# A change to a kernel

A Trainium2 kernel in raw Bass. Each change is traced through the code before it is run; then its result is given, and at the end why.

## The inputs

From the reference program:

~~~python
kernel_name = 'mk_gnn_preln_d4_gnn_r8_937a58'
~~~

The reference program's inputs, by name, type and shape:

~~~text
x: float32 [6250, 128]
src: int32 [100000]
dst: int32 [100000]
edge_attr_3: float32 [100000, 3]
edge_attr_50: float32 [100000, 50]
edge_attr_64: float32 [100000, 64]
edge_weight: float32 [100000]
L0_gnn_W_lin: float32 [128, 128]
L0_gnn_b_lin: float32 [128]
L0_gnn_W_att: float32 [256, 4]
L0_gnn_b_att: float32 [4]
L1_gnn_Wdesc: float32 [128, 64]
L1_gnn_Wi: float32 [128, 128]
L1_gnn_bi: float32 [128]
L1_gnn_Wj: float32 [128, 128]
L1_gnn_bj: float32 [128]
L1_gnn_Wri1: float32 [3, 128, 128]
L1_gnn_bri1: float32 [3, 128]
L1_gnn_Wri2: float32 [3, 128, 128]
L1_gnn_bri2: float32 [3, 128]
L1_gnn_Wd: float32 [128, 128]
L1_gnn_bd: float32 [128]
L1_gnn_u: float32 [128]
L1_gnn_Wra1: float32 [2, 128, 128]
L1_gnn_bra1: float32 [2, 128]
L1_gnn_Wra2: float32 [2, 128, 128]
L1_gnn_bra2: float32 [2, 128]
L2_gnn_msg_w: float32 [256, 128]
L2_gnn_msg_b: float32 [128]
L2_gnn_msg_g: float32 [128]
L2_gnn_msg_beta: float32 [128]
L2_gnn_upd_w: float32 [256, 128]
L2_gnn_upd_b: float32 [128]
L2_gnn_upd_g: float32 [128]
L2_gnn_upd_beta: float32 [128]
L2_gnn_gate_w: float32 [128, 1]
L2_gnn_gate_b: float32 [1]
L3_gnn_mlp_w1: float32 [128, 50]
L3_gnn_mlp_b1: float32 [128]
L3_gnn_mlp_w2: float32 [128, 128]
L3_gnn_mlp_b2: float32 [128]
L3_gnn_lin1_w: float32 [128, 128]
L3_gnn_lin2_w: float32 [128, 128]
L3_gnn_lin2_b: float32 [128]
~~~

## The kernel

This version passes the check below. Parts that the changes do not touch are left out, as marked.

~~~python
from contextlib import ExitStack
import concourse.bass as bass
from concourse import mybir
ALU = mybir.AluOpType
ACT = mybir.ActivationFunctionType
F32 = mybir.dt.float32
BF16 = mybir.dt.bfloat16
F16 = mybir.dt.float16
I32 = mybir.dt.int32
AX = mybir.AxisListType.X
P = 128
N = 6250
# ... lines 13 to 16 left out
T = 784
EP = T * P
PAD_KEY = NP - 1
SLOTS = T + NB - 1
G = 4
STEPS = SLOTS // G
TSTEPS = T // G
# ... lines 24 to 37 left out
AW = H + 1
# ... lines 39 to 53 left out
BANK = 512
# ... lines 55 to 61 left out
        self.i, self.half, self.par, self.fourth, self.quad, self.ring = i, half, par, fourth, quad, ring
# ... lines 63 to 71 left out
    def wait(self, back=0):
# ... lines 73 to 77 left out
def run_steps(eng, chain, stages, n, unroll=2):
    lag = max(t[1] for t in stages)
    total = max(t[1] + (t[3] if len(t) > 3 else n) for t in stages)
    first = max(lag + 2, 2)
    while unroll and (n - first) % unroll:
        first += 1
    def one(r, k=None):
        for t in stages:
            c, size = r - t[1], (t[2] if len(t) > 2 else 1)
            if c % size or (k is None and not 0 <= c < (t[3] if len(t) > 3 else n)):
                continue
            steps = []
            for i in range(c, c + size):
                if k is None:
                    steps.append(Step(i, i // 2, i % 2, i // 4, i % 4, i % RING, i // RING))
                else:
                    steps.append(Step(unroll * k + i, (unroll // 2) * k + i // 2, i % 2, (unroll // 4) * k + i // 4,
                                      i % 4, i % RING, (unroll // RING) * k + i // RING))
            t[0](steps if size > 1 else steps[0])
    if not unroll or n < first + 2 * unroll:
        for r in range(total):
            one(r)
        return
    for r in range(first):
        one(r)
    rounds = (n - first) // unroll
    for u in range(unroll):
        before = chain.done
        one(first + u)
        chain.per = chain.per + chain.done - before if u else chain.done - before
    first += unroll
    with eng.Fori(0, rounds - 1) as k:
        chain.loop = k
        start = chain.done
        for u in range(unroll):
            one(first + u, k)
        assert chain.done - start == chain.per
    chain.loop = None
    chain.done = start + chain.per * (rounds - 1)
    for r in range(n, total):
        one(r)
def wait_step(eng, sem, st, back=0):
# ... lines 120 to 123 left out
def wait_tiles(eng, sem, st):
    eng.wait_ge(sem, min(st.i + 1, TSTEPS) if isinstance(st.i, int) else st.i + 1)
# ... lines 126 to 141 left out
def dram(kn, name, shape, dt=F32):
    return kn.nc.dram_tensor(name, shape, dt, kind="Internal").ap()
def phase(kn, name, build, psums=(), sbufs=(), sems=(), pairs=()):
    nc = kn.nc
    with ExitStack() as ctx:
        res, used = {}, []
        for n, shape, dt in psums:
            res[n] = ctx.enter_context(nc.psum_tensor(f"{name}_{n}", shape, dt))
        for n, shape, dt in sbufs:
            res[n] = ctx.enter_context(nc.sbuf_tensor(f"{name}_{n}", shape, dt))
        for n in sems:
            res[n] = nc.alloc_semaphore(f"{name}_{n}")
            used.append(res[n])
        for n in pairs:
            res[n] = [nc.alloc_semaphore(f"{name}_{n}{j}") for j in range(2)]
            used += res[n]
        bodies = build(res)
        own = {n: nc.alloc_semaphore(f"{name}_{n}_own") for n in bodies}
        used += list(own.values())
        with nc.Block() as block:
            for eng_name, body in bodies.items():
                def run(eng, body=body, sem=own[eng_name]):
                    body(eng, Chain(eng, sem))
                {"sync": block.sync, "tensor": block.tensor, "vector": block.vector,
                 "scalar": block.scalar, "gpsimd": block.gpsimd}[eng_name](run)
        nc.clear_and_free_semaphores(used)
        nc.all_engine_barrier()
def setup(kn, ctx):
    nc = kn.nc
    def sb(name, shape, dt=F32):
        return ctx.enter_context(nc.sbuf_tensor(name, shape, dt))
    kn.X = sb("x_nodes", [P, NB, H])
    kn.ident = sb("ident", [P, P])
    kn.identb = sb("identb", [P, P], BF16)
    kn.ones = sb("ones", [P, P])
    kn.iota = sb("iota", [P, P])
    kn.iotab = sb("iotab", [P, P], BF16)
    kn.pcol = sb("pcol", [P, 1])
    kn.zero1 = sb("zero1", [P, 1])
    kn.half1 = sb("half1", [P, 1])
    kn.cap1 = sb("cap1", [P, 1])
    kn.eps1 = sb("eps1", [P, 1])
    kn.hp1 = sb("half_pi", [P, 1])
    kn.softcols = sb("softcols", [P, 2])
    kn.start = sb("start", [P, 2, NB])
    kn.count = sb("count", [P, 2, NB])
    kn.slot_reg = sb("slot_reg", [P, SLOTS], I32)
    kn.kept_reg = sb("kept_reg", [P, SLOTS], I32)
    kn.cols = sb("columns", [P, 4, SLOTS])
    kn.local = kn.cols[:, :, :].rearrange("p (q c) s -> p q c s", c=2)[:, :, 1, :]
    kn.wt = kn.cols[:, 0, :]
    kn.src_of = kn.cols[:, 2, :].bitcast(I32)
    kn.W = sb("k_weights", [P, len(MATS), H])
    kn.V = sb("k_vectors", [P, len(VECS)])
    kn.R = sb("k_rows", [P, len(ROWS), H])
    kn.tab0 = sb("table", [P, NB * TW])
    kn.TB = kn.tab0[:, 0:NB * H].rearrange("p (b h) -> p b h", h=H)
    kn.sjt = sb("sj_parts", [P, 3, HEADS, NB], BF16)
    kn.node_ld = nc.alloc_semaphore("node_ld")
    kn.low_st = nc.alloc_semaphore("low_st")
    kn.first_sent = nc.alloc_semaphore("first_sent")
    kn.cut = sb("k_cut", [P, SLOTS])
    kn.first = kn.cut[:, 0:8 * NB].rearrange("p (b k) -> p b k", k=8)
    kn.first_at = sb("first_at", [P, NB], I32)
def node_buffers(kn, ctx):
    def sb(name, shape, dt=F32):
        return ctx.enter_context(kn.nc.sbuf_tensor(name, shape, dt))
    kn.dst_of = sb("k_dst_of", [P, T], I32)
    kn.both = sb("both", [P, 2 * NB * AW])
    kn.sums0 = kn.both[:, 0:NB * AW]
    kn.Hn = kn.sums0[:, 0:NB * H].rearrange("p (b h) -> p b h", h=H)
    kn.odd = kn.both[:, NB * AW:]
    kn.AC = kn.odd[:, 0:NB * H].rearrange("p (b h) -> p b h", h=H)
    kn.gate = sb("gate", [P, NB])
def flat(kn, t):
    return t[:, :, :].rearrange("p b h -> p (b h)")
def constants(kn):
    def sb(name, shape, dt):
        return kn.keys_ctx.enter_context(kn.nc.sbuf_tensor(name, shape, dt))
    ins = kn.ins
    kn.lo_rows = dram(kn, "lo_rows", (2, EP), F16)
    kn.before = sb("before", [P, P], F32)
    kn.beforeh, kn.penh, kn.identh, kn.onesh, kn.iotah = (
        sb(n, [P, P], F16) for n in ("beforeh", "penh", "identh", "onesh", "iotah"))
    kn.twiceh = sb("twiceh", [P, P], F16)
    kn.tile_counts = sb("tile_counts", [P, GT * NB], F32)
    kn.tile_base = sb("tile_base", [P, 2, GT * NB], F16)
    kn.kin = sb("kin", [P, 2, T], I32)
    kn.klh = sb("klh", [P, 2, T], F16)
    kn.khh = sb("khh", [P, 2, T], F16)
    kn.klf = sb("klf", [P, T], F32)
    kn.linb = sb("linb", [P, 2, T], F16)
    def build(r):
# ... lines 235 to 240 left out
        def vector(e, ch):
# ... lines 242 to 253 left out
            ch(e.tensor_copy(kn.identb[:, :], kn.ident[:, :]))
# ... lines 255 to 270 left out
        def sync(e, ch):
# ... lines 272 to 278 left out
            for n, t in ((kn.W, ins["mats"]), (kn.V, ins["vecs"])):
                e.dma_start(n[tuple([slice(None)] * len(t.shape))], t).then_inc(kn.node_ld, 16)
            e.dma_start(kn.R[:, :, :].rearrange("p r h -> p (r h)"),
                        ins["rows"].to_broadcast([P, len(ROWS) * H])).then_inc(kn.node_ld, 16)
# ... lines 283 to 286 left out
    phase(kn, "const", build, sbufs=[("ii", [P, P], I32), ("ip", [P, 1], I32), ("lin", [P, 2, T], I32),
                                     ("a", [P, 2, T], I32), ("b", [P, 2, T], I32), ("c", [P, 2, T], I32)],
          sems=["ready", "pad", "ld", "lo"])
def spread_low(kn, e, out, steps, i):
    return e.tensor_tensor(out, kn.klh[:, 1, None, i * GT:(i + 1) * GT].to_broadcast([P, P, GT]), steps[:, :, :], ALU.is_equal)
def spread_high(kn, e, out, steps, i):
    return e.tensor_tensor(out, kn.khh[:, :, None, i * GT:(i + 1) * GT].to_broadcast([P, 2, NB, GT]),
                           steps[:, None, 0:NB, :].to_broadcast([P, 2, NB, GT]), ALU.is_equal)
def both_hot(kn, e, out, i):
    return e.tensor_tensor(out, kn.khh[:, :, bass.ds(i * GT, GT)].unsqueeze(3).to_broadcast([P, 2, GT, NB]),
                           kn.iotah[:, None, None, 0:NB].to_broadcast([P, 2, GT, NB]), ALU.is_equal)
# ... lines 298 to 304 left out
def front(kn):
# ... lines 306 to 309 left out
    kn.firsts = dram(kn, "firsts", (EP, 8))
    def build(r):
        def vector(e, ch):
            e.memset(r["zero"][:, :], 0.0).then_inc(r["zero_ok"], 1)
            ch(e.tensor_copy(r["steps"][:, :, :], kn.iotah[:, :].unsqueeze(2).to_broadcast([P, P, GT])))
# ... lines 315 to 390 left out
        def tensor(e, ch):
            for i in range(total):
# ... lines 393 to 418 left out
                if i < n:
                    e.wait_ge(r["hot"], i + 1)
                    for j in range(GT):
                        e.matmul(r["hs"][:, 0:NB], r["los"][:, i % 3, :, j], r["hi"][:, i % 3, 1, :, j],
                                 start=(i == 0 and j == 0), stop=(i == n - 1 and j == GT - 1), skip_group_check=True)
                    e.matmul(r["hd"][:, 0:GT * NB], r["to_row"][:, P - i:2 * P - i], r["hi"][:, i % 3, 0, :, :].rearrange("p b t -> p (b t)"),
                             start=(i == 0), stop=(i == n - 1), skip_group_check=True).then_inc(r["pe"], 1)
# ... lines 426 to 449 left out
    phase(kn, "front", build, psums=[(m, [P, BANK], F32) for m in ("hs", "hd", "pA", "pB")],
# ... lines 451 to 457 left out
def offsets(kn):
    half = SLOTS // 2
    nt = -(-T // P)
    def build(r):
        def tensor(e, ch):
            e.matmul(r["small"][:, 0:NB], kn.before[:, :], kn.count[:, 1, :], start=True, stop=True)
            e.matmul(r["small"][:, NB:2 * NB], kn.ones[:, :], kn.count[:, 1, :], start=True, stop=True,
                     skip_group_check=True)
            e.wait_ge(r["grouped"], 1)
            e.matmul(r["small"][:, 2 * NB:3 * NB], kn.before[:, :], r["group"][:, :], start=True, stop=True,
                     skip_group_check=True)
            e.matmul(r["small"][:, 3 * NB:4 * NB], kn.ones[:, :], r["group"][:, :], start=True, stop=True,
                     skip_group_check=True).then_inc(r["sums"], 1)
# ... lines 471 to 546 left out
    phase(kn, "offsets", build, psums=[("small", [P, 512], F32), ("tiles", [P, 2, 2, 512], F32)],
# ... lines 548 to 553 left out
def sort(kn):
# ... lines 555 to 557 left out
    kn.by_src_rec = dram(kn, "src_records", (EP, P))
    def bank(st, u):
        return ((1, 2, 0, 2) if st.par else (0, 1, 2, 0))[u]
    def build(r):
        def sync(e, ch):
            def load_rows(st):
                wait_step(e, r["turned"], st, 2)
                for q in range(2):
                    e.dma_start(r["rows"][:, st.par, q, :],
                                kn.lo_rows[q:q + 1, bass.ds(st.i * (GT * P), GT * P)].to_broadcast([P, GT * P])
# ... lines 568 to 574 left out
            run_steps(e, ch, [(load_rows, 0), (load_records, 1)], n, 0)
        def vector(e, ch):
            e.memset(r["rec"][:, :, :, :], 0.0).then_inc(r["cleared"], 1)
            e.tensor_copy(r["upto"][:, 3, GT - 1, :], kn.start[:, 1, :]).then_inc(r["bumped"], 1)
            def bump(st):
# ... lines 580 to 582 left out
                e.tensor_tensor(r["upto"][:, st.quad, :, :],
                                r["prefix"][:, 0:GT * NB].rearrange("p (t b) -> p t b", b=NB),
                                r["upto"][:, (st.quad + 3) % 4, GT - 1:GT, :].to_broadcast([P, GT, NB]), ALU.add
# ... lines 586 to 594 left out
            def score(st, u):
                e.wait_ge(r["looked"], st.i * 4 + (u + 1))
                e.tensor_tensor(r["prod"][:, 2 * u:2 * u + 2, :, :],
                                r["sj"][:, bank(st, u), 0:2 * wide].rearrange("p (t k b) -> p t k b", t=2, k=HEADS),
                                r["ohhi"][:, st.quad, 0, 2 * u:2 * u + 2, :].unsqueeze(2).to_broadcast([P, 2, HEADS, NB]),
                                ALU.mult).then_inc(r["scored"], 1)
            def place(st):
                wait_step(e, r["ranked"], st)
                wait_step(e, r["placed"], st, 1)
                e.tensor_tensor(r["pick"][:, 1, :, :], r["rank"][:, 0:GT * NB].rearrange("p (t b) -> p t b", b=NB),
# ... lines 605 to 607 left out
                e.tensor_tensor(r["pick"][:, 0, :, :], r["drank"][:, 0:GT * NB].rearrange("p (t b) -> p t b", b=NB),
# ... lines 609 to 612 left out
                ch(e.tensor_reduce(r["pos"][:, st.par, :], r["pick"][:, 1, :, :], AX, ALU.add))
                wait_quad(e, r, "rec_ld", st, 1)
                wait_step(e, r["dtaken"], st)
                ch(e.tensor_reduce(r["rec"][:, st.quad, :, W_POS], r["pick"][:, 0, :, :], AX, ALU.add))
# ... lines 617 to 626 left out
            run_steps(e, ch, [(bump, 2), (place, 3), (hot, 0), (finish, 3)], n, 0)
        def scalar(e, ch):
# ... lines 629 to 650 left out
            run_steps(e, ch, [(wide_hot, 1), (low, 0), (keys, 2), (mask, 1)], n, 0)
            ch.wait()
        def tensor(e, ch):
            def prefix(st):
# ... lines 655 to 658 left out
                for j in range(GT):
                    ins = e.matmul(r["prefix"][:, j * NB:GT * NB].rearrange("p (t b) -> p t b", b=NB),
                                   r["ohlo"][:, st.par, j, :],
                                   r["ohhi"][:, st.quad, 1, j:j + 1, :].to_broadcast([P, GT - j, NB]),
                                   start=(j == 0), stop=(j == GT - 1), skip_group_check=True)
                ins.then_inc(r["prefixed"], 1)
            def same(st):
                wait_step(e, r["turned"], st)
                wait_step(e, r["masked"], st, 1)
                for h in range(2):
                    e.matmul(r["same"][:, h, :, :], kn.identh[:, :], kn.penh[:, None, :].to_broadcast([P, 4, P]),
                             start=True, stop=False, skip_group_check=True)
                    for j in range(4):
                        t = r["ohTs"][:, st.quad, (4 * h + j) * P:(4 * h + j + 1) * P]
                        ins = e.matmul(r["same"][:, h, j, :], t, t, start=False, stop=(j == 3), skip_group_check=True)
                ins.then_inc(r["same_done"], 1)
            def rank(st):
# ... lines 676 to 679 left out
                for j in range(GT):
                    out, at = r["rank"][:, j * NB:(j + 1) * NB], slice(j * P, (j + 1) * P)
                    upto = r["upto"][:, st.quad, j - 1, :] if j else r["upto"][:, (st.quad + 3) % 4, GT - 1, :]
                    e.matmul(out, r["ohTf"][:, st.par, at], upto, start=True, stop=False, skip_group_check=True)
                    ins = e.matmul(out, r["mask"][:, st.par, j, :], r["ohhi"][:, st.quad, 1, j, :],
                                   start=False, stop=True, skip_group_check=True)
                ins.then_inc(r["ranked"], 1)
            def drank(st):
# ... lines 688 to 690 left out
                e.matmul(out, kn.beforeh[:, :], r["ohhi"][:, st.quad, 0, :, :].rearrange("p t b -> p (t b)"),
                         start=True, stop=False, skip_group_check=True)
                for k, t in enumerate((kn.twiceh, kn.identh)):
                    ins = e.matmul(out, t[:, bass.ds(st.i, 1)].to_broadcast([P, P]), kn.tile_base[:, k, :],
                                   start=False, stop=(k == 1), skip_group_check=True)
                ins.then_inc(r["dranked"], 1)
            def look(st, u):
# ... lines 698 to 700 left out
                for i in range(2):
                    t = r["ohTd"][:, st.quad, (2 * u + i) * P:(2 * u + i + 1) * P]
                    for part in range(3):
                        ins = e.matmul(r["sj"][:, bank(st, u), i * wide:(i + 1) * wide], t,
                                       kn.sjt[:, part, :, :].rearrange("p k b -> p (k b)"), start=(part == 0),
                                       stop=(part == 2), skip_group_check=True)
# ... lines 707 to 713 left out
            run_steps(e, ch, [(prefix, 1), (same, 1), (late, 3), (rank, 2), (drank, 2), (early, 2)], n, 0)
        def gpsimd(e, ch):
# ... lines 716 to 724 left out
            run_steps(e, ch, [(send, 0)], n, 0)
# ... lines 726 to 729 left out
    phase(kn, "sort", build, psums=[("same", [P, 2, 4, P], F32), ("prefix", [P, BANK], F32),
                                    ("rank", [P, BANK], F32), ("drank", [P, BANK], F32),
                                    ("sj", [P, 3, BANK], F32)],
               sbufs=[("rows", [P, 2, 2, GT * P], F16), ("rec", [P, 4, GT, P], F32), ("ohlo", [P, 2, GT, P], F16),
                      ("ohhi", [P, 4, 2, GT, NB], F16), ("ohTs", [P, 4, GT * P], F16), ("ohTd", [P, 4, GT * P], BF16),
                      ("ohTf", [P, 2, GT * P], F32), ("dist", [P, GT, P], F16), ("mask", [P, 2, GT, P], F16), ("pick", [P, 2, GT, NB], F32),
# ... lines 736 to 740 left out
def mat(kn, name, rows=P):
# ... lines 742 to 749 left out
def slot_values(kn, e, regs, st, which, first=0):
    e.load(regs, kn.slot_reg[which:which + 1, bass.ds(st.i * G + first * G, G)])
    return [e.snap(g, min_val=0, max_val=(T if which % 64 == 0 else NB) - 1) for g in regs]
def add_stages(kn, e, ch, r, q, lag, into):
# ... lines 754 to 770 left out
    return [(stage(j), lag, 1, STEPS) for j in range(G)]
def hot_stages(kn, e, ch, r, q, lag, back, ring, scale=None):
# ... lines 773 to 787 left out
    return [(stage(j), lag, 1, STEPS) for j in range(G)]
# ... lines 789 to 791 left out
def l0_segments(kn):
    kn.run_ml = dram(kn, "run_ml", (EP, 2 * HEADS))
# ... lines 794 to 800 left out
    both = hl.rearrange("p (c k) -> p c k", k=2 * HEADS)
    piece = T // PIECES
    def build(r):
# ... lines 804 to 822 left out
        def vector(e, ch):
# ... lines 824 to 842 left out
            ch(e.tensor_scalar(r["through"][:, :], r["any"][:, :].to_broadcast([P, HEADS]), -1.0, 1.0, ALU.mult, ALU.add))
# ... lines 844 to 865 left out
            ch(e.tensor_scalar(r["ends"][:, 0:HEADS], r["any"][:, :].to_broadcast([P, HEADS]), NEG, None, ALU.mult))
# ... lines 867 to 905 left out
    phase(kn, "l0g", build, psums=[(n, [P, BANK], F32) for n in ("pa", "pb", "pc")],
# ... lines 907 to 912 left out
def l0_messages(kn):
    kn.by_dst = dram(kn, "dst_rows", (EP + SPARE * P, DROW))
# ... lines 915 to 920 left out
    def build(r):
        def sync(e, ch):
# ... lines 923 to 926 left out
            ready = [(c + 1) * part // G for c in range(7)] + [STEPS]
# ... lines 928 to 930 left out
        def vector(e, ch):
# ... lines 932 to 981 left out
            def msg_b(st):
# ... lines 983 to 985 left out
                ch(e.tensor_tensor(r["out"][:, st.quad, :, 0:H].rearrange("p j (k c) -> p j k c", k=HEADS),
                                   r["hs"][:, st.quad, :, 0:H].rearrange("p j (k c) -> p j k c", k=HEADS),
                                   a.unsqueeze(3).to_broadcast([P, G, HEADS, H // HEADS]), ALU.mult))
# ... lines 989 to 1006 left out
            run_steps(e, ch, [(alpha_a, 6), (msg_a, 7), (local_a, 1), (alpha_b, 6), (msg_b, 7), (alpha_c, 6),
                              (local_b, 1), (msg_c, 7), (table, 3)], STEPS, 0)
            e.wait_ge(r["msg_ok"], STEPS)
# ... lines 1010 to 1014 left out
        def tensor(e, ch):
            def turn(st):
                wait_step(e, r["hot"], st)
                wait_step(e, r["ohT_ok"], st, 2)
                for j in range(G):
                    ins = e.transpose(r["pT"][:, st.par, j, :], r["oh"][:, st.quad, j, :], kn.identb[:, :])
                ins.then_inc(r["turned"], 1)
            def pick(st):
                blocks = slot_values(kn, e, kn.slot_regs["tensor"], st, 96)
                if isinstance(st.i, int) and st.i == 0:
                    e.wait_ge(r["table_ok"], 1)
                wait_step(e, r["ohT_ok"], st)
                wait_step(e, r["rows_ok"], st, 2)
                for j in range(G):
# ... lines 1029 to 1035 stand in the diff
                e.activation(r["a"][:, st.quad, :, :], r["a"][:, st.quad, :, :], ACT.Exp).then_inc(r["exp_ok"], 1)
            def rows(st):
                wait_step(e, r["picked"], st)
                wait_step(e, r["msg_ok"], st, 4)
                e.activation(r["hs"][:, st.quad, :, :], r["pX"][:, st.par, :, 0:TW], ACT.Copy).then_inc(r["rows_ok"], 1)
            def copy(st):
                wait_step(e, r["turned"], st)
                wait_step(e, r["picked"], st, 4)
                e.activation(r["ohT"][:, st.quad, :, :], r["pT"][:, st.par, 0:G, :], ACT.Copy).then_inc(r["ohT_ok"], 1)
            def meta(st):
                tiles = slot_values(kn, e, kn.slot_regs["scalar"], st, 64)
                wait_step(e, r["loaded"], st)
# ... lines 1048 to 1051 left out
            run_steps(e, ch, [(meta, 0), (exp, 5), (rows, 3), (copy, 1)], STEPS, 0)
        def gpsimd(e, ch):
# ... lines 1054 to 1056 left out
                e.indirect_dma_start(r["ml"][:, b, :], None, kn.run_ml[:, :],
                                     bass.IndirectOffsetOnAxis(ap=r["at"][:, b:b + 1], axis=0), bounds_check=EP - 1
                                     ).then_inc(r["got"], 16)
            def send(st):
                wait_step(e, r["msg_ok"], st)
                take_waits(e, kn.tally)
                for j in range(G):
                    e.indirect_dma_start(kn.by_dst[:, :],
                                         bass.IndirectOffsetOnAxis(ap=r["idx"][:, st.quad, j:j + 1], axis=0),
                                         r["out"][:, st.quad, j, :], None).then_inc(r[f"sent{st.quad}"], 16)
            run_steps(e, ch, [(send, 0)], STEPS, 0)
# ... lines 1068 to 1074 stand in the diff
                      ("f", [P, NB], F32), ("at", [P, NB], I32), ("l", [P, NB, HEADS], F32),
                      ("ml", [P, NB, 2 * HEADS], F32), ("meta", [P, RING, G, META], F32), ("turns", [32, SLOTS], I32)],
               sems=["at_ok", "got", "table_ok", "spare", "hot", "turned", "ohT_ok", "picked", "rows_ok", "a_ok", "exp_ok", "msg_ok",
                     "loaded", "meta_ok"] + [f"ld{c}" for c in range(8)] + [f"sent{j}" for j in range(4)])
def l0_sums(kn):
    by_tile = kn.by_dst[0:EP, :].rearrange("(t p) c -> p t c", p=P)
    def sums(r, st, j):
        return r["pR"][:, st.quad, j // 2, (j % 2) * 256:(j % 2) * 256 + AW]
    def kept(kn, e, name, st):
        regs = kn.slot_regs[name]
        e.load(regs, kn.kept_reg[0:1, bass.ds(st.i * G, G)])
# ... lines 1086 to 1088 left out
    def build(r):
        def sync(e, ch):
# ... lines 1091 to 1095 left out
            run_steps(e, ch, [(load, 0)], TSTEPS, 0)
        def gpsimd(e, ch):
            def take(st):
                at = kept(kn, e, "gpsimd", st)
                if not isinstance(st.i, int) or st.i < TSTEPS:
# ... lines 1101 to 1107 left out
            run_steps(e, ch, [(take, 1, 1, STEPS)], TSTEPS, 0)
            e.wait_ge(r["taken"], STEPS)
            ch(e.tensor_copy(kn.src_of, kn.cols[:, 2, :]))
            ch.wait()
        def vector(e, ch):
# ... lines 1113 to 1121 left out
            def accumulate(e, st, j):
                acc = (kn.odd if j % 2 else kn.sums0)[:, bass.ds(blocks[j] * AW, AW)]
                return e.tensor_tensor(acc, acc, sums(r, st, j), ALU.add)
            def add(st):
# ... lines 1126 to 1133 left out
                if not (isinstance(st.i, int) and st.i == STEPS - 1):
# ... lines 1135 to 1142 left out
            run_steps(e, ch, [(add, 5, 1, STEPS), (hot, 2, 1, STEPS), (add_rest, 5, 1, STEPS)], TSTEPS, 0)
            ch.wait()
            e.wait_ge(r["added"], STEPS)
        def scalar(e, ch):
# ... lines 1147 to 1155 left out
            run_steps(e, ch, [(hot, 2, 1, STEPS)], TSTEPS, 0)
            ch.wait()
        def tensor(e, ch):
# ... lines 1159 to 1167 left out
            run_steps(e, ch, [(add, 3, 1, STEPS)], TSTEPS, 0)
        return dict(sync=sync, gpsimd=gpsimd, vector=vector, scalar=scalar, tensor=tensor)
    phase(kn, "l0m", build, psums=[("pR", [P, 4, 2, BANK], F32)],
               sbufs=[("rows", [P, KEPT0 * G * DROW], F32), ("oh", [P, 3, G, P], F32)],
               sems=["taken", "hot", "hot_rest", "summed", "added"] + [f"ld{j}" for j in range(RING)])
def gather_rows(kn, e, r, table, width, columns, used, ring=4, steps=STEPS):
# ... lines 1174 to 1188 left out
def soft_layers(kn, name, layers, columns=()):
# ... lines 1190 to 1196 left out
    def build(r):
# ... lines 1198 to 1208 left out
        def tensor(e, ch):
            e.wait_ge(r["made"], 1)
            for i in products:
# ... lines 1212 to 1220 left out
                if lay.w == "turn":
# ... lines 1222 to 1230 left out
        def vector(e, ch):
# ... lines 1232 to 1238 left out
            for i in range(n + 2):
                lay, c = layers[min(i, n - 1) // NW], i % NW
                if i < n and lay.into is not None:
                    e.wait_ge(r["product"], upto(products, i))
                    state = wide(kn, lay.into, c)
                    if lay.w == "turn":
# ... lines 1245 to 1284 left out
                    ch.until(done[i - 1])
                    e.activation(part(i - 1), part(i - 1), ACT.Ln, bias=kn.half1[:, 0:1], scale=0.5
                                 ).then_inc(r["logged"], 1)
                if i < len(softs):
                    if lay.into is not None:
                        ch.until(clamped)
                        ch(e.activation(part(i), part(i), ACT.Exp, bias=kn.cap1[:, 0:1], scale=-1.0))
                    else:
                        e.wait_ge(r["clamped"], upto(clamps, i))
                        ch(e.activation(part(i), part(i), ACT.Exp))
                    done[i] = ch.done
        return dict(tensor=tensor, vector=vector, scalar=scalar)
# ... lines 1297 to 1302 stand in the diff
        wait_step(e, used, st, 4)
        e.dma_start(r["rec"][:, st.quad, :, 0:width], rows[:, bass.ds(st.i * G, G), column:column + width]
                    ).then_inc(r[f"ld{st.quad}"], 16)
    return load
def kept_tile(r, at):
    return r["prod"][:, bass.ds(at * P, P)]
def kept_step(r, st):
    return r["prod"][:, bass.ds((st.i % KEEP) * (G * P), G * P)]
def kept_values(kn, e, st):
    regs = kn.slot_regs["tensor"]
    e.load(regs, kn.kept_reg[64:65, bass.ds(st.i * G, G)])
    return [e.snap(g, min_val=0, max_val=KEEP * G - 1) for g in regs]
def l1_edges(kn):
    def build(r):
# ... lines 1317 to 1324 left out
        def sync(e, ch):
            run_steps(e, ch, [(load_records(kn, e, r, C64, A64, r["rec_turned"]), 0)], TSTEPS, 0)
        def gpsimd(e, ch):
            gather_rows(kn, e, r, kn.l1_rows, H, kn.dst_of, r["prod_ok"], RING, TSTEPS)
        def tensor(e, ch):
            def turn_rec(st):
# ... lines 1331 to 1333 left out
                for u in range(2):
                    ins = e.transpose(r["pD"][:, st.par, u * P:(u + 1) * P],
                                      r["rec"][:, st.quad, 2 * u:2 * u + 2, :].rearrange("p q c -> p (q c)"), kn.ident[:, :])
                ins.then_inc(r["rec_turned"], 1)
            def mults(st):
# ... lines 1339 to 1343 left out
                        at = slice(q * A64, (q + 1) * A64)
                        ins = e.matmul(r["pG"][:, st.par, q, u * P:(u + 1) * P], r["dT"][at, st.par, u, :], w[at, :],
                                       start=True, stop=True)
                        if u:
                            ins.then_inc(r["g_done"], 1)
            def add(st):
                kept = kept_values(kn, e, st)
                wait_step(e, r["hot"], st)
                wait_tiles(e, r["prod_ok"], st)
                wait_step(e, r["added"], st, 2)
                for j in range(G):
# ... lines 1355 to 1361 stand in the diff
                if not isinstance(st.i, int) or st.i > 1:
                    e.wait_ge(r["g_done"], st.i * 2 - 2)
                e.activation(r["dT"][:, st.par, :, :].rearrange("p u c -> p (u c)"), r["pD"][:, st.par, 0:2 * P], ACT.Copy
                             ).then_inc(r["dT_ok"], 1)
            run_steps(e, ch, [(copy_rec, 0)], TSTEPS, 0)
        def vector(e, ch):
            def prod(st):
                e.wait_ge(r["g_done"], st.i * 2 + 2)
                e.wait_ge(r[f"got{st.ring}"], st.eighth * (16 * G) + 16 * G)
                wait_step(e, r["summed"], st, 4)
                e.tensor_tensor(kept_step(r, st).rearrange("p (u q c) -> p q u c", u=2, q=2),
# ... lines 1373 to 1377 left out
            run_steps(e, ch, in_turn(add_stages(kn, e, ch, r, 1, 6, kn.MT), hot_stages(kn, e, ch, r, 1, 4, 2, 2))
                      + [(prod, 4)], TSTEPS, 0)
            e.wait_ge(r["added"], STEPS)
        return dict(sync=sync, tensor=tensor, scalar=scalar, vector=vector, gpsimd=gpsimd)
    phase(kn, "l1e", build, psums=[("pD", [P, 2, BANK], F32), ("pG", [P, 2, 2, BANK], F32),
# ... lines 1383 to 1386 left out
def l1_layers(kn):
    ln2 = [(f"bri1_{k}", 1.0, -LN2) for k in range(3)] + [(f"bra1_{k}", 1.0, -LN2) for k in range(2)]
    shifted = [("bd", 1.0, -LN2), ("bd", -1.0, CAP), ("bd", 1.0, "bra2_0")]
    lay = [Layer(kn.MT, w="turn", src=kn.MT, into=kn.AC, y=kn.AC)]
    for k in range(3):
        lay.append(Layer(kn.TB, w=f"Wri1_{k}", src=kn.MT, bias=f"bri1_{k}", less=k))
        lay.append(Layer(kn.MT, w=f"Wri2_{k}", src=kn.TB, into=kn.AC, plus=f"bri2_{k}", y=kn.AC))
    lay.append(Layer(kn.TB, w="Wd", src=kn.MT, into=kn.Hn, scale="u", y=kn.Hn, less=5, cap=6))
    lay.append(Layer(kn.MT, w="Wra1_0", src=kn.TB, bias="bra1_0", less=3))
    lay.append(Layer(kn.TB, w="Wra2_0", src=kn.MT, into=kn.Hn, plus=7, y=kn.Hn))
    lay.append(Layer(kn.MT, w="Wra1_1", src=kn.TB, bias="bra1_1", less=4))
# ... lines 1398 to 1447 left out
def l1_nodes(kn):
    kn.dst_local = dram(kn, "dst_local", (SLOTS * P,), BF16)
    kn.l1_rows = dram(kn, "l1_rows", (NP, H))
    even = kn.sums0[:, :].rearrange("p (b w) -> p b w", w=AW)
    odd = kn.odd[:, :].rearrange("p (b w) -> p b w", w=AW)
    own = kn.tab0[:, :].rearrange("p (b w) -> p b w", w=TW)
    left = SLOTS - 6 * P
    def build(r):
# ... lines 1456 to 1461 left out
        def pick(name, k):
            return r[name][:, k % 2, :]
        def parted(name, k):
            return pick(name, k).rearrange("p (h c) -> p h c", h=2)
        def blocks(name, k):
            return pick(name, k).rearrange("p (j c) -> p j c", c=P)
        def gpsimd(e, ch):
            e.wait_ge(r["none_ok"], 1)
            for k in range(GROUPS):
                t, acc, o = group(own[:, :, 0:H], k), group(even[:, :, 0:H], k), group(odd[:, :, 0:H], k)
                ch(e.tensor_tensor(t, t, r["none"][:, GROUPS * k:GROUPS * (k + 1)].unsqueeze(2).to_broadcast([P, GROUPS, H]),
# ... lines 1473 to 1483 left out
        def tensor(e, ch):
# ... lines 1485 to 1489 left out
            def product_i(k):
# ... lines 1491 to 1493 left out
                for h in range(2):
                    ins = e.matmul(r["pI"][:, k % 2, h, 0:SEC], mat(kn, "Wi"), pick("s", k)[:, h * SEC:(h + 1) * SEC],
                                   start=True, stop=True)
                ins.then_inc(r["prod_i"], 1)
            def turn(k):
                for q in halves(k):
# ... lines 1500 to 1503 left out
                    for j, b in enumerate(members(q)):
                        ins = e.transpose(four(r["pT"], q)[:, j, :], kn.Hn[:, b, :], kn.ident[:, :])
# ... lines 1506 to 1516 left out
            for i in range(GROUPS + 2):
                if i > 1:
                    product_i(i - 2)
                if i < GROUPS:
                    turn(i)
                if i > 1:
                    product_j(i - 2)
        def vector(e, ch):
            ch(e.tensor_tensor(kn.count[:, 0, :], even[:, :, H], odd[:, :, H], ALU.add))
# ... lines 1526 to 1538 left out
            def add(k):
                e.wait_ge(r["summed"], k + 1)
                x = group(kn.X, k)
                e.tensor_tensor(x, x, group(even[:, :, 0:H], k), ALU.add).then_inc(r["added"], 1)
# ... lines 1543 to 1563 left out
            def add_j(k):
                for q in halves(k):
                    e.wait_ge(r["prod_j"], q + 1)
                    n = len(members(q))
                    e.tensor_tensor(few_blocks(kn.TB, q), four(r["pJ"], q),
                                    row(kn, "bj").unsqueeze(1).to_broadcast([P, n, H]), ALU.add).then_inc(r["added_j"], 1)
# ... lines 1570 to 1598 left out
        def scalar(e, ch):
# ... lines 1600 to 1609 left out
            def copy(k):
                for q in halves(k):
                    e.wait_ge(r["turned"], q + 1)
                    e.activation(few_blocks(kn.Hn, q), four(r["pT"], q), ACT.Copy).then_inc(r["copied"], 1)
            def cap(k):
                if k > 1:
                    e.wait_ge(r["maxed"], k - 1)
                for q in halves(k):
                    m = members(q)
                    e.activation(blocks("part", k)[:, m[0] - GROUPS * k:m[-1] + 1 - GROUPS * k, :], four(r["pT"], q), ACT.Relu,
# ... lines 1620 to 1626 left out
            def both_exp(k):
                for n in ("i", "j"):
                    e.wait_ge(r[f"clamped_{n}"], k + 1)
                    ch(e.activation(pick(f"part_{n}", k), pick(f"part_{n}", k), ACT.Exp))
            def both_log(k):
                for back, n in ((1, "i"), (0, "j")):
                    ch.wait(back)
                    e.activation(pick(f"part_{n}", k), pick(f"part_{n}", k), ACT.Ln, bias=kn.half1[:, 0:1], scale=0.5
                                 ).then_inc(r[f"logged_{n}"], 1)
            for i in range(GROUPS + 3):
# ... lines 1637 to 1641 left out
                if 0 < i <= GROUPS:
                    e.wait_ge(r["capped1"], 2 * i)
                    ch(e.activation(pick("part", i - 1), pick("part", i - 1), ACT.Exp, bias=kn.cap1[:, 0:1], scale=-1.0))
# ... lines 1645 to 1647 left out
                if 0 < i <= GROUPS:
                    ch.until(exped)
                    e.activation(pick("part", i - 1), pick("part", i - 1), ACT.Ln, bias=kn.half1[:, 0:1], scale=0.5
# ... lines 1651 to 1666 left out
    phase(kn, "l1n", build, psums=[("pT", [P, 2, BANK], F32), ("pI", [P, 2, 2, BANK], F32), ("pJ", [P, 2, BANK], F32)],
# ... lines 1668 to 1673 left out
def l2_nodes(kn):
    kn.l2_rows = dram(kn, "l2_rows", (NP, H))
    w = MATS.index("msg_top")
    w3 = kn.W[:, w:w + 3, :].rearrange("p m h -> p (m h)")
    def build(r):
        def tensor(e, ch):
# ... lines 1680 to 1685 left out
            def turn_out(q):
# ... lines 1687 to 1689 left out
                for j, b in enumerate(members(q)):
                    ins = e.transpose(four(r["pT"], q)[:, j, :], kn.Hn[:, b, :], kn.ident[:, :])
# ... lines 1692 to 1709 left out
        def vector(e, ch):
            e.memset(kn.AC[:, :, :], 0.0).then_inc(r["cleared"], 1)
            for k in range(GROUPS + 1):
# ... lines 1713 to 1718 left out
                if k:
                    x, h = group(kn.X, k - 1), group(kn.Hn, k - 1)
                    e.wait_ge(r["normed0"], 2 * k)
                    ch(e.tensor_tensor(r["gz"][:, :, :], h, row(kn, "gate_w").unsqueeze(1).to_broadcast([P, GROUPS, H]),
# ... lines 1723 to 1742 left out
        def scalar(e, ch):
            for k in range(GROUPS + 1):
                if k < GROUPS:
                    group_root(kn, e, r, k, 0)
                if k:
                    for q in halves(k - 1):
# ... lines 1749 to 1751 left out
                        e.activation(r["hT"][:, q % 2, 0:len(members(q)), :], four(r["pT"], q), ACT.Copy
# ... lines 1753 to 1771 left out
    phase(kn, "l2t", build, psums=[("pA", [P, 2, BANK], F32), ("pT", [P, 2, BANK], F32), ("pC", [P, 4, BANK], F32)],
# ... lines 1773 to 1775 left out
def l2_finish(kn):
    kn.l3_rows = dram(kn, "l3_rows", (NP, H))
    def over(name):
        return row(kn, name).unsqueeze(1).to_broadcast([P, GROUPS, H])
    def build(r):
        def tensor(e, ch):
            for k in range(GROUPS + 3):
# ... lines 1783 to 1797 left out
                if k > 2:
                    for q in halves(k - 3):
# ... lines 1800 to 1802 left out
                        for j, b in enumerate(members(q)):
                            ins = e.transpose(four(r["pT"], q)[:, j, :], kn.Hn[:, b, :], kn.ident[:, :])
# ... lines 1805 to 1813 left out
        def vector(e, ch):
# ... lines 1815 to 1823 left out
            for k in range(GROUPS + 2):
# ... lines 1825 to 1835 left out
                if 0 < k <= GROUPS:
                    t, x, h = group(kn.TB, k - 1), group(kn.X, k - 1), group(kn.Hn, k - 1)
                    g = r["g"][:, GROUPS * (k - 1):GROUPS * k].unsqueeze(2).to_broadcast([P, GROUPS, H])
# ... lines 1839 to 1849 left out
        def scalar(e, ch):
            for k in range(GROUPS + 3):
# ... lines 1852 to 1866 left out
                if k > 2:
                    for q in halves(k - 3):
# ... lines 1869 to 1871 left out
                        e.activation(r["hT"][:, q % 2, 0:len(members(q)), :], four(r["pT"], q), ACT.Copy
# ... lines 1873 to 1883 left out
    phase(kn, "l3t", build, psums=[(n, [P, 2, BANK], F32) for n in ("pA", "pC", "pT", "pB")],
# ... lines 1885 to 1888 left out
def l2_edges(kn):
    def build(r):
# ... lines 1891 to 1894 left out
        def sync(e, ch):
            def load(st):
                wait_step(e, r["turned"], st, 4)
                e.dma_start(r["lrow"][:, st.quad, :],
                            kn.dst_local[None, bass.ds(st.i * (G * P), G * P)].to_broadcast([P, G * P])
                            ).then_inc(r[f"ld{st.quad}"], 16)
            run_steps(e, ch, [(load, 0)], STEPS, 0)
        def gpsimd(e, ch):
            gather_rows(kn, e, r, kn.l2_rows, H, kn.src_of, r["v_ok"])
        def tensor(e, ch):
            def v(st):
# ... lines 1906 to 1908 left out
                e.matmul(r["pV"][:, st.quad, :, :].rearrange("p j c -> p (j c)"), kn.ident[:, :],
                         r["rows"][:, st.quad, :, :].rearrange("p j c -> p (j c)"), start=True, stop=False,
                         skip_group_check=True)
                wait_step(e, r["turned"], st)
                for j in range(G):
                    ins = e.matmul(r["pV"][:, st.quad, j, :], r["ohT"][:, st.par, j, :], block(kn, kn.TB, blocks[j]),
                                   start=False, stop=(j == G - 1), skip_group_check=True)
# ... lines 1916 to 1924 left out
            run_steps(e, ch, [(add, 6), (v, 2)], STEPS, 0)
        def scalar(e, ch):
# ... lines 1927 to 1938 left out
            run_steps(e, ch, [(relu, 5), (square, 3)], STEPS, 0)
        def vector(e, ch):
# ... lines 1941 to 1959 left out
            def shifted(st):
# ... lines 1961 to 1963 left out
                e.tensor_tensor(r["z"][:, st.quad, :, :], r["pV"][:, st.quad, :, :], row(kn, "msg_beta").unsqueeze(1).to_broadcast([P, G, H]), ALU.add
                                ).then_inc(r["affine"], 1)
            run_steps(e, ch, [(std, 4)] + in_turn(add_stages(kn, e, ch, r, 0, 7, kn.AC),
                                                  hot_stages(kn, e, ch, r, 0, 4, 4, 4, kn.wt))
                      + [(scaled, 4), (turned, 1), (shifted, 4)], STEPS, 0)
            e.wait_ge(r["added"], STEPS)
        return dict(sync=sync, gpsimd=gpsimd, tensor=tensor, scalar=scalar, vector=vector)
    phase(kn, "l2e", build, psums=[("pV", [P, 4, G, P], F32), ("pR", [P, 2, G, P], F32)],
# ... lines 1972 to 1975 left out
def l3_edges(kn):
    wide = 64
    def build(r):
# ... lines 1979 to 1986 left out
        r["soft"] = piece(2 * BANK).rearrange("p (k c) -> p k c", k=2)
        r["s"] = piece(2 * BANK).rearrange("p (k c) -> p k c", k=2)
        def sync(e, ch):
            e.wait_ge(r["cleared"], 1)
            run_steps(e, ch, [(load_records(kn, e, r, 0, A50, r["rec_turned"]), 0)], TSTEPS, 0)
        def gpsimd(e, ch):
            gather_rows(kn, e, r, kn.l3_rows, H, kn.dst_of, r["prod_ok"], RING, TSTEPS)
        def tensor(e, ch):
            def turn_rec(st):
# ... lines 1996 to 1998 left out
                for u in range(2):
                    ins = e.transpose(r["pD"][:, st.par, u * P:(u + 1) * P],
# ... lines 2001 to 2007 left out
            def even(st):
                wait_step(e, r["dT_ok"], st)
                wait_step(e, r["s_ok"], st, 2)
                hidden(st, 0).then_inc(r["even"], 1)
            def odd(st):
                wait_step(e, r["even"], st)
                hidden(st, 1).then_inc(r["h_done"], 1)
            def filt(st):
                wait_step(e, r["s_ok"], st)
                wait_step(e, r["prod_ok"], st, 2)
                for j in range(G):
                    at = (j % 2) * 2 + j // 2
                    ins = e.matmul(r["pW"][:, st.par, j, :], r["s"][:, st.par, at * P:(at + 1) * P], mat(kn, "mlp_w2"),
                                   start=True, stop=True)
                ins.then_inc(r["w_done"], 1)
            def add(st):
                kept = kept_values(kn, e, st)
                wait_step(e, r["hot"], st)
                wait_tiles(e, r["prod_ok"], st)
                wait_step(e, r["added"], st, 2)
                for j in range(G):
# ... lines 2029 to 2035 stand in the diff
                wait_step(e, r["rec_turned"], st)
                wait_step(e, r["h_done"], st, 2)
                e.activation(r["dT"][:, st.par, :, :].rearrange("p u c -> p (u c)"), r["pD"][:, st.par, 0:2 * P], ACT.Copy).then_inc(r["dT_ok"], 1)
            def soft(st):
                wait_step(e, r["h_done"], st)
                wait_step(e, r["s_ok"], st, 2)
                t = r["soft"][:, st.par, :]
                ch(e.activation(t, r["pH"][:, st.par, :], ACT.Relu, bias=kn.softcols[:, 0:1], scale=-1.0))
                ch.wait()
                ch(e.activation(t, t, ACT.Exp, bias=kn.cap1[:, 0:1], scale=-1.0))
                ch.wait()
                e.activation(t, t, ACT.Ln, bias=kn.half1[:, 0:1], scale=0.5).then_inc(r["log_ok"], 1)
            run_steps(e, ch, [(soft, 3), (copy_rec, 1)], TSTEPS, 0)
        def vector(e, ch):
# ... lines 2050 to 2054 left out
            def biased(st):
                wait_step(e, r["w_done"], st)
                e.tensor_tensor(r["pW"][:, st.par, :, :], r["pW"][:, st.par, :, :],
                                row(kn, "mlp_b2").unsqueeze(1).to_broadcast([P, G, H]), ALU.add).then_inc(r["w_ok"], 1)
# ... lines 2059 to 2067 left out
            run_steps(e, ch, [(ssp, 4), (biased, 6)]
                      + in_turn(add_stages(kn, e, ch, r, 1, 8, kn.AC), hot_stages(kn, e, ch, r, 1, 6, 2, 2, kn.cut))
                      + [(prod, 6)], TSTEPS, 0)
            e.wait_ge(r["added"], STEPS)
        return dict(sync=sync, tensor=tensor, scalar=scalar, vector=vector, gpsimd=gpsimd)
    phase(kn, "l3e", build, psums=[("pD", [P, 2, BANK], F32), ("pH", [P, 2, BANK], F32), ("pW", [P, 2, G, P], F32),
                                    ("pR", [P, 2, G, P], F32)],
               sbufs=[("prod", [P, KEEP * G * P], F32)],
               sems=["cleared", "hot", "even", "rec_turned", "dT_ok", "h_done", "log_ok", "s_ok",
                     "w_done", "w_ok", "prod_ok", "summed", "added"]
               + [f"ld{j}" for j in range(4)] + [f"got{j}" for j in range(RING)])
def l3_finish(kn):
    whole = N // P
    def build(r):
        def tensor(e, ch):
            def turn(k):
# ... lines 2084 to 2098 left out
            turn(0)
            for k in range(GROUPS):
                if k + 1 < GROUPS:
                    turn(k + 1)
                product(k)
        def vector(e, ch):
# ... lines 2105 to 2107 left out
            def bias(k):
                for q in halves(k):
                    e.wait_ge(r["product"], q + 1)
                    n = len(members(q))
                    e.tensor_tensor(few_blocks(kn.MT, q), r["p"][:, q % 4, 0:n * P].rearrange("p (j c) -> p j c", c=P),
                                    row(kn, "lin2_b").unsqueeze(1).to_broadcast([P, n, H]), ALU.add).then_inc(r["biased"], 1)
# ... lines 2114 to 2163 left out
    phase(kn, "l3c", build, psums=[("p", [P, 4, BANK], F32), ("pA", [P, 2, BANK], F32)],
          sbufs=[("part", [P, 2, GROUPS, P], F32), ("T", [P, 4, 4, P], F32)],
          sems=["product", "copied", "biased", "clamped", "logged", "maxed", "turned", "added", "kept", "st"])
def layout(inp):
# ... lines 2168 to 2188 left out
    for k, n in (("ri1", 3), ("ri2", 3), ("ra1", 2), ("ra2", 2)):
        for i in range(n):
            m[f"W{k}_{i}"] = f["L1_gnn_W" + k][i].T
            v[f"b{k}_{i}"] = f["L1_gnn_b" + k][i]
# ... lines 2193 to 2195 left out
    for i, n in enumerate(MATS):
        a["mats"][:m[n].shape[0], i, :m[n].shape[1]] = m[n]
        if n in ("mlp_w1", "Wdesc"):
            a["mats"][64:64 + m[n].shape[0], i, :] = m[n]
# ... lines 2200 to 2209 left out
def build_program(nc, ins, out):
    kn = Buffers()
    kn.nc, kn.ins, kn.out = nc, ins, out
    kn.tally = nc.alloc_semaphore("tally")
    kn.slot_regs = {n: [e.alloc_register(f"slot{j}") for j in range(G)]
                    for n, e in (("vector", nc.vector), ("tensor", nc.tensor), ("scalar", nc.scalar), ("sync", nc.sync),
                                ("gpsimd", nc.gpsimd))}
    kn.add_regs = [[nc.vector.alloc_register(f"add{h}_{j}") for j in range(G)] for h in range(2)]
# ... lines 2218 to 2232 left out
        kn.MT = ctx.enter_context(nc.sbuf_tensor("spare", [P, NB, H], F32))
# ... lines 2234 to 2241 left out
def kernel(**inputs):
# ... lines 2243 to 2248 left out
    args = {n: nc.dram_tensor(n, arrays[n].shape, _mybir.dt.from_np(arrays[n].dtype), kind="ExternalInput").ap()
# ... lines 2250 to 2254 left out
~~~

## The check

Each version is built for the chip and then run in the instruction-level simulator with its race detector on. The run must end, and the outputs must be finite and agree with the reference within bounds. A version can fail by a data race, a semaphore race, a deadlock, NaN or inf, wrong values, a read of memory that it has not written, or a refusal by the build. The simulator fills memory that was never written with NaN and refuses most reads of bytes that still belong to an earlier tile. The race detector takes semaphore waits and drains, with what follows from them, as order. Queue order serves between TensorE's matmuls and transposes, except in the row-tile case below; on another engine it does not order a compute instruction's write after an earlier compute instruction's read, whatever the distance. It also counts as data races, when nothing orders them, two engines on one PSUM bank and 32-partition quadrant, reads included; two matmuls from different row tiles of one tiling mode into one bank and quadrant; and two Pool instructions in which different Q7 cores both read or both write the same 16 partitions, the cores being counted from each operand's start partition. A wait on an engine's compute instruction covers its earlier compute instructions. Most reads of SBUF or PSUM bytes last written under another tensor's name are refused, padding included.

## Change 1, to the kernel above

~~~diff
--- before.py
+++ after.py
@@ -1029,7 +1029,9 @@
                     ins = e.matmul(r["pX"][:, st.par, j, 0:TW], r["ohT"][:, st.quad, j, :],
                                    kn.tab0[:, bass.ds(blocks[j] * TW, TW)], start=True, stop=True)
                 ins.then_inc(r["picked"], 1)
-            run_steps(e, ch, [(pick, 3), (turn, 1)], STEPS, 0)
+            def extra(st):
+                keep_busy(kn, e, r["pZ"][:, :], 3)
+            run_steps(e, ch, [(pick, 3), (extra, 3), (turn, 1), (extra, 1)], STEPS, 0)
         def scalar(e, ch):
             def exp(st):
                 wait_step(e, r["a_ok"], st)
@@ -1068,7 +1070,7 @@
             for j in range(4):
                 e.wait_ge(r[f"sent{j}"], 16 * G * (STEPS // 4))
         return dict(sync=sync, vector=vector, tensor=tensor, scalar=scalar, gpsimd=gpsimd)
-    phase(kn, "l0d", build, psums=[("pT", [P, 2, 2 * G, P], BF16), ("pX", [P, 2, G, 2 * P], F32)],
+    phase(kn, "l0d", build, psums=[("pT", [P, 2, 2 * G, P], BF16), ("pX", [P, 2, G, 2 * P], F32), ("pZ", [P, BANK], F32)],
                sbufs=[("oh", [P, 4, G, P], BF16), ("ohT", [P, 4, G, P], F32),
                       ("out", [P, 4, G, DROW], F32), ("hs", [P, 4, G, TW], F32), ("a", [P, 4, G, HEADS], F32), ("t", [P, 4, G], F32),
                       ("idx", [P, 4, G], I32), ("dump", [P, SPARE], F32), ("ispare", [P, SPARE], I32),
@@ -1297,6 +1299,10 @@
     phase(kn, name, build, psums=[("p", [P, 4, 2, BANK], F32)],
           sbufs=[("part", [P, 4, 2, SEC], F32), ("cols", [P, max(1, len(columns))], F32)],
           sems=["made", "product", "updated", "clamped", "logged", "maxed"])
+def keep_busy(kn, e, out, n):
+    for _ in range(n):
+        e.matmul(out.rearrange("p (j c) -> p j c", c=P), kn.identb[:, :],
+                 kn.identb[:, None, :].to_broadcast([P, out.shape[-1] // P, P]), start=True, stop=True, skip_group_check=True)
 def load_records(kn, e, r, column, width, used):
     rows = kn.by_src_rec.rearrange("(t p) c -> p t c", p=P)
     def load(st):
@@ -1355,7 +1361,9 @@
                     ins = e.matmul(r["pR"][:, st.par, j, :], r["oh"][:, st.par, j, :], kept_tile(r, kept[j]),
                                    start=True, stop=True)
                 ins.then_inc(r["summed"], 1)
-            run_steps(e, ch, [(mults, 1), (add, 3, 1, STEPS), (turn_rec, 0)], TSTEPS, 0)
+            def extra(st):
+                keep_busy(kn, e, r["pD"][:, 1 - st.par, 2 * P:4 * P], 4)
+            run_steps(e, ch, [(mults, 1), (extra, 1), (add, 3, 1, STEPS), (turn_rec, 0), (extra, 0)], TSTEPS, 0)
         def scalar(e, ch):
             def copy_rec(st):
                 wait_step(e, r["rec_turned"], st)
@@ -2029,7 +2037,9 @@
                     ins = e.matmul(r["pR"][:, st.par, j, :], r["oh"][:, st.par, j, :], kept_tile(r, kept[j]),
                                    start=True, stop=True)
                 ins.then_inc(r["summed"], 1)
-            run_steps(e, ch, [(add, 7, 1, STEPS), (filt, 5), (even, 2), (turn_rec, 0), (odd, 2)], TSTEPS, 0)
+            def extra(st):
+                keep_busy(kn, e, r["pD"][:, st.par, 2 * P:4 * P], 3)
+            run_steps(e, ch, [(add, 7, 1, STEPS), (filt, 5), (even, 2), (extra, 2), (turn_rec, 0), (odd, 2)], TSTEPS, 0)
         def scalar(e, ch):
             e.preload_act_table_set("natural_log_exp_and_others")
             def copy_rec(st):
~~~

### Trace

1. The diff, hunk by hunk.
- Hunk 1 (`l0_messages`, tensor): adds stage `extra`, three filler matmuls into `r["pZ"][:, :]`, at lags 3 and 1. No semaphore.
- Hunk 2: adds PSUM tensor `pZ`, `[P, BANK]` F32, to phase `l0d`.
- Hunk 3: defines `keep_busy`: `n` matmuls, lhsT `kn.identb`, rhs `kn.identb` broadcast to `[P, out.shape[-1] // P, P]`, `start=True, stop=True`, with no wait and no `then_inc`.
- Hunk 4 (`l1_edges`, tensor): `extra` writes `pD[:, 1 - st.par, 256:512]` four times, at lag 1 after `mults` and at lag 0 after `turn_rec`.
- Hunk 5 (`l3_edges`, tensor): `extra` writes `pD[:, st.par, 256:512]` three times, at lag 2, after `even`.

2. PSUM space in `l0d`. `pT` is `[P, 2, 8, 128]` BF16: 2·8·128·2 = 4096 bytes, 2 banks. `pX` is `[P, 2, 4, 256]` F32: 8192 bytes, 4 banks. `pZ` is 2048 bytes, 1 bank. The sum is 14336 of 16384 bytes per partition. Each size is a whole number of banks, so `pZ` shares a bank with neither neighbour.

3. Operands of `keep_busy`. Both inputs are BF16 in SBUF, and the output is F32 in PSUM. For `pZ` the output is `[128, 4, 128]`, 512 columns, exactly one bank. For `pD[..., 256:512]` it is `[128, 2, 128]`, bytes 1024 to 2047 of one bank. The rhs keeps the partition in dim 0 and has a zero step on a later dim; its shape `[128, 4, 128]` or `[128, 2, 128]` equals the output's. `kn.identb` is allocated in `setup` and written by `ch(e.tensor_copy(kn.identb[:, :], kn.ident[:, :]))` in phase `const`, and every phase ends in `nc.all_engine_barrier()`. No printed line writes it later. `keep_busy` is defined below `l0_messages` but is looked up only when the program is built, so the name resolves.

4. Hunk 1. Does any other engine touch the bank of `pZ`? The name is new and only TensorE writes it; nothing reads it. The fillers are full 128-row matmuls, ordered among themselves by the queue. The increments stay on the last `transpose` of `turn` and the last matmul of `pick`, so the counts of `turned` and `picked` are unchanged. With `STEPS` = (784 + NB − 1)/4, both extra stages run over 0 ≤ c < `STEPS` and the largest lag remains 3. This hunk is clean.

5. Layout of `pD`. It is `[P, 2, BANK]` F32, so `pD[:, 0]` and `pD[:, 1]` are one bank each. `turn_rec` writes columns 0:256 of bank `st.par`; ScalarE's `copy_rec` reads `pD[:, st.par, 0:2 * P]` on all 128 partitions. The fillers use columns 256:512 of the same banks. The Trainium skill, "PSUM — Partial Sum Buffer", states that two engines on one bank and quadrant collide even at disjoint columns, so each filler must be ordered against each `copy_rec` on its bank. The same page says `start=True` clears bits and not data, so the transposed values in 0:256 survive.

6. Hunk 4, order on TensorE. With `unroll` 0, round r issues `mults(r−1)`, `extra(r−1)`, `add(r−3)`, `turn_rec(r)`, `extra(r)`. The lag-1 filler writes bank 1 − (r−1)%2 = r%2. The lag-0 filler writes bank 1 − r%2 = (r−1)%2.
- r = 0: `turn_rec(0)` into bank 0, filler into bank 1.
- r = 1: `mults(0)`, filler into bank 1, `turn_rec(1)` into bank 1, filler into bank 0.
- r = 2: `mults(1)`, filler into bank 0, `turn_rec(2)` into bank 0, filler into bank 1.
- r = 100: filler into bank 0, `turn_rec(100)` into bank 0, filler into bank 1.
- r = 196 (`TSTEPS` = 196): `mults(195)`, filler into bank 0; its last reader was `copy_rec(194)`.

7. Hunk 4, earlier reads. The lag-0 filler of round r writes the bank that `copy_rec(r−1)` reads. Is that read over? `mults(r−1)` precedes the filler and consumes `dT[at, st.par, u, :]`, which `copy_rec(r−1)` writes before `.then_inc(r["dT_ok"], 1)`. The wait in `mults` lies in lines 1339 to 1343, which are left out. The read of `dT` in a passing version needs order after that instruction, and a wait on it also covers `copy_rec(r−2)`, the last reader for the lag-1 filler.

8. Hunk 4, later reads. `copy_rec(r)` begins with `wait_step(e, r["rec_turned"], st)`, raised by the last transpose of `turn_rec(r)`. The lag-1 filler of round r is queued before it. The lag-0 filler into bank (r−1)%2 is queued before `turn_rec(r+1)`, the producer for the next read there. The Trainium skill, "TensorE: Matmul & The Clock Gate", states that matmuls start and end in program order, so that increment covers both fillers. `mults` uses 64-row tiles, but writes `pG`, other banks. No race shows here.

9. Hunk 5, order on TensorE. Round r issues `add(r−7)`, `filt(r−5)`, `even(r−2)`, `extra(r−2)`, `turn_rec(r)`, `odd(r−2)`. The filler writes bank (r−2)%2 = r%2.
- r = 2: `even(0)`, filler into bank 0, `turn_rec(2)` into bank 0.
- r = 3: `even(1)`, filler into bank 1, `turn_rec(3)` into bank 1.
- r = 101: `even(99)`, filler into bank 1, `turn_rec(101)` into bank 1.
- r = 197: `even(195)`, filler into bank 1, no `turn_rec`.

10. Hunk 5, both directions. The last reader of bank r%2 is `copy_rec(r−2)`, which raises `dT_ok`. `even(r−2)` opens with `wait_step(e, r["dT_ok"], st)` for that same step, directly before the filler; at r = 2 it waits for `copy_rec(0)`, at r = 197 for `copy_rec(195)`. The next reader `copy_rec(r)` waits on `rec_turned` for step r, whose transposes follow the filler in the queue. `copy_rec(r−1)` may run at the same time, but reads the other bank. Both sides are closed by printed waits. The output of `hidden` is left out; `soft` reads its result from `pH`, a different tensor from `pD`.

11. Phase ends. In `l0d` the last filler, `extra(STEPS−1)` at lag 3, follows `pick(STEPS−1)` with no increment. In `l1e` the last one is in round 196, followed by `add(193)` onward, whose `summed` increments cover it; in `l3e` `odd(195)` and later `add` stages follow. The trailing `pZ` writes are followed by the end of the block and `nc.all_engine_barrier()`; whether the barrier drains TensorE the Trainium skill does not say. Printed accesses to that PSUM space in the next phase come from `pR`, whose matmuls queue behind the fillers and whose readers depend on those matmuls.

12. Weighing. No wait or increment is added, moved or removed, so a deadlock or semaphore race has no source. The filler results are identity blocks in columns nothing reads, so values are unaffected. Space fits at 7 of 8 banks. The riskiest new access is the lag-0 filler in `l1_edges` into `pD[:, 1 - st.par, 2 * P:4 * P]`; it is closed by the order that `mults(r−1)` needs on `copy_rec(r−1)` through `dT_ok`, with the wait itself unprinted. The matching access in `l3_edges` is closed by `wait_step(e, r["dT_ok"], st)`. The version is expected to pass, with a PSUM bank conflict as the residual risk.

Verdict before the run: it passes the check (chance of passing: 80 in 100).

### Result

The version passed the check. It also gave the right result on a Trainium2 chip.

## Why change 1 passed

A near version failed with a data race:

~~~text
PsumBankConflict: PSUM bank conflict (core 0): PE WRITE(l3e_pD) and the earlier Activation READ(l3e_pD) both use PSUM bank 1, partitions 0-31, and nothing orders them: the earlier instruction is Activation instruction #5614 and engine PE is only synchronized with Activation instructions through #5613.
Prior Instruction I-150598 : ACT Activation wait:S[l3e_rec_turned]>=2 out=[dt.float32@table_set+2304:[[6909, 128], [1, 256]]] in=[dt.float32@l3e_pD_set+512:[[1024, 128], [1, 256]], 0, 1, 0] func=ActivationFunctionType.Copy  update:S[l3e_dT_ok]++1
[cut]
~~~

From that version to this one:

~~~diff
--- before.py
+++ after.py
@@ -2039,6 +2039,6 @@
                 ins.then_inc(r["summed"], 1)
             def extra(st):
-                keep_busy(kn, e, r["pD"][:, 1 - st.par, 2 * P:4 * P], 3)
-            run_steps(e, ch, [(add, 7, 1, STEPS), (filt, 5), (even, 2), (turn_rec, 0), (odd, 2), (extra, 2)], TSTEPS, 0)
+                keep_busy(kn, e, r["pD"][:, st.par, 2 * P:4 * P], 3)
+            run_steps(e, ch, [(add, 7, 1, STEPS), (filt, 5), (even, 2), (extra, 2), (turn_rec, 0), (odd, 2)], TSTEPS, 0)
         def scalar(e, ch):
             e.preload_act_table_set("natural_log_exp_and_others")
~~~

The easiest place to break was the filler in `l3_edges`, which writes columns 256:512 of a `pD` bank whose columns 0:256 ScalarE reads in `copy_rec`. The Trainium skill, "PSUM — Partial Sum Buffer", states the rule: two engines on one bank and quadrant collide even at disjoint columns.

In round r, `extra(r−2)` writes `pD[:, st.par, 2 * P:4 * P]`, bank r%2. It follows `even`, whose `wait_step(e, r["dT_ok"], st)` covers `copy_rec(r−2)`, the last reader of that bank. It precedes `turn_rec(r)`, whose `rec_turned` increment releases the next reader.

The near version wrote `pD[:, 1 - st.par, ...]` at the end of the round, which is bank (r−1)%2. In round 2 that is bank 1, read by `copy_rec(1)`, while `even(0)` had waited only for `copy_rec(0)`. The message agrees: I-150598 waits `l3e_rec_turned>=2`, reads `l3e_pD_set+512`, bank 1, and is Activation #5614, while PE is ordered only through #5613. The PE write is cut from the message. The printed TensorE writers of `pD` are `turn_rec` and the filler. `turn_rec(1)` precedes this read, and `turn_rec(3)` follows `even(1)`, which waits for `copy_rec(1)`. That leaves the filler of step 0, and the filler's bank and place in the round are all that the diff changes.

The index `1 - st.par` also stands in the passing `l1_edges`. There `mults(r−1)` runs earlier in the round and consumes the `dT` that `copy_rec(r−1)` writes, so its unprinted wait likely orders the filler.

The trace in hindsight. Step 10 decided it, closing both sides of the `l3_edges` filler with `wait_step(e, r["dT_ok"], st)` and `rec_turned`; its remark that `copy_rec(r−1)` reads the other bank marks where the near version failed. Step 7 rested on the left-out wait in `mults`, step 10 on the left-out output of `hidden`, and step 11 on an unprinted wait for the readers of `pR` and an open question about the barrier. The pass settles that the detector found no unordered pair at these places and that the build accepts the broadcast operand and the 7 banks. Whether the barrier drains TensorE on the chip is not isolated by any run; the chip run shows only a right result.

To carry over. When filler matmuls are put into unused columns of a double-buffered PSUM tensor, work out per round which bank each one hits, then find the TensorE wait before it that covers that bank's last reader and the increment after it that gates the next reader.
